# A change to a kernel

A Trainium2 kernel in raw Bass. Each change is traced through the code before it is run; then its result is given, and at the end why.

## The inputs

The reference program's inputs, by name, type and shape:

~~~text
L0_attn_X: float32 [2, 4096, 256]
L0_attn_W_in: float32 [1288, 256]
L0_attn_conv_w: float32 [768, 4]
L0_attn_conv_b: float32 [768]
L0_attn_dt_bias: float32 [8]
L0_attn_A_log: float32 [8]
L0_attn_D: float32 [8]
L0_attn_norm_w: float32 [512]
L0_attn_W_out: float32 [256, 512]
L0_ffn_gate_w: float32 [256, 64]
L0_ffn_shared_gate_w: float32 [256, 1]
L0_ffn_shared_gate_up_w: float32 [256, 1024]
L0_ffn_shared_down_w: float32 [512, 256]
L0_ffn_expert_gate_up_w: float32 [64, 256, 256]
L0_ffn_expert_down_w: float32 [64, 128, 256]
~~~

## The kernel

This version passes the check below. Parts that the changes do not touch are left out, as marked.

~~~python
import numpy as np
import concourse.bass as bass
from concourse import mybir
from concourse.alu_op_type import AluOpType as ALU
from contextlib import ExitStack
F32 = mybir.dt.float32
F32R = mybir.dt.float32r
BF16 = mybir.dt.bfloat16
U32 = mybir.dt.uint32
ACT = mybir.ActivationFunctionType
AX = mybir.AxisListType
P = 128
NB, LEN, DM = 2, 4096, 256
STEPS = LEN // P
TILES = NB * STEPS
TOK = NB * LEN
KD = DM // P
DI, NH, HD, NS = 512, 8, 64, 128
# ... lines 19 to 22 left out
KI = DI // P
EPS = 1e-5
NE, TOPK, CAP = 64, 8, 128
# ... lines 26 to 31 stand in the diff
            return i + d if inner or 0 <= i + d < STEPS else None
        self.cur, self.prev, self.prev2 = at(0), at(-1), at(-2)
        self.nxt, self.nxt2, self.far = at(1), at(2), at(5)
def is_number(j):
    return isinstance(j, int)
def plain(v):
    return v.bitcast(F32)
def follows(step):
    return not is_number(step) or step > 0
def pipeline(eng, iteration):
    first, last = 2, STEPS - 5
# ... lines 43 to 48 left out
def build(nc, x_d, w_in_d, conv_w_d, conv_b_d, dt_bias_d, a_log_d, d_d, norm_w_d, w_out_d,
# ... lines 50 to 55 left out
    with ctx:
        def sb(name, shape, dt=F32):
            return ctx.enter_context(nc.sbuf_tensor(name, shape, dt))
        phase = []
        def sem(name):
            if not phase:
                phase.append(ExitStack())
            phase.append(phase[0].enter_context(nc.semaphore(name)))
            return phase[-1]
        def end_phase():
            numbers = sorted(s.num for s in phase[1:])
# ... lines 67 to 77 left out
        def sems(name, n=2):
            return [sem(f"{name}{k}") for k in range(n)]
        x_all = sb("x_all", [P, NB, STEPS, DM])
        counts = sb("counts", [P, STEPS * P])
        shared_tanh = sb("shared_tanh", [P, NB, STEPS])
        identity = sb("identity", [P, P])
        upto = sb("upto", [P, P])
# ... lines 85 to 90 stand in the diff
        bank_w = ctx.enter_context(nc.psum_tensor("bank_w", [P, 512], F32))
        bank_ty = ctx.enter_context(nc.psum_tensor("bank_ty", [P, NB, 512], F32))
        bank_p = ctx.enter_context(nc.psum_tensor("bank_p", [P, NB, 512], F32))
        bank_s = ctx.enter_context(nc.psum_tensor("bank_s", [P, 2, 512], F32))
        memory = ExitStack()
        arena = [memory.enter_context(nc.sbuf_tensor("mamba_arena", [P, 21250], F32)), 0]
        def view(*shape):
            n = int(np.prod(shape))
            v = arena[0][:, arena[1]:arena[1] + n]
            arena[1] += n
            assert arena[1] <= arena[0].shape[1], arena[1]
            names = "abcd"[:len(shape)]
            if len(shape) > 1:
                v = v.rearrange(f"p ({' '.join(names)}) -> p {' '.join(names)}",
                                **{k: s for k, s in zip(names[1:], shape[1:])})
            return v
# ... lines 107 to 112 left out
        dt_bias = view(NB, NH)
        a_neg = view(NB, NH)
        d_skip = view(NH)
# ... lines 116 to 123 left out
        decay = view(NB, NH, P)
        cb = view(NB, P)
        b_tok = view(NB, NS)
        x_tok = view(NB, NH, HD)
        xdt = view(NB, NH, HD)
        xw = view(NB, NH, HD)
        y = view(NB, NH, HD)
        yt = view(NB, KI, P)
        state = view(NB, NH, HD)
# ... lines 133 to 137 left out
        decays = view(3, NB, NH)
        st_x, st_o, st_2 = view(NB, 6), view(NB, 6), view(NB, 6)
        mv_x, mv_o, mv_2 = view(NB, 2), view(NB, 2), view(NB, 2)
        ve_x, ve_o, ve_2 = view(NB), view(NB), view(NB)
# ... lines 142 to 148 stand in the diff
        expd = view(NB, NE)
        rest = view(NB, NE)
        picked = view(NB, NE)
        top_sum = view(NB)
        top_inv = view(NB)
        chosen = memory.enter_context(nc.sbuf_tensor("chosen", [P, NB, NE], BF16))
        def part(name, *shape):
            return memory.enter_context(nc.sbuf_tensor(name, [P, *shape], F32R))
# ... lines 157 to 164 stand in the diff
        s_sel = sem("s_sel")
        s_wload = sem("s_wload")
        s_wraw = sem("s_wraw")
# ... lines 168 to 173 stand in the diff
                for m, v in ((identity, 0.0), (upto, 1.0), (beyond, 1.0), (ones, 1.0), (minus_half, -0.5)):
                    nc.gpsimd.memset(m[:, :], v).then_inc(s_mem, 1)
                pool.wait_ge(s_mem, 5)
                nc.gpsimd.affine_select(out=identity[:, :], in_=identity[:, :], compare_op=ALU.not_equal,
                                        fill=1.0, base=0, pattern=[[-1, P]], channel_multiplier=1).then_inc(s_sel, 1)
                nc.gpsimd.affine_select(out=upto[:, :], in_=upto[:, :], compare_op=ALU.is_ge,
                                        fill=0.0, base=0, pattern=[[1, P]], channel_multiplier=-1).then_inc(s_sel, 1)
                nc.gpsimd.affine_select(out=beyond[:, :], in_=beyond[:, :], compare_op=ALU.is_gt,
                                        fill=0.0, base=0, pattern=[[-1, P]], channel_multiplier=1).then_inc(s_sel, 1)
            @block.vector
            def _(dve):
                nc.vector.memset(zeros[:, :], 0.0)
                nc.vector.memset(raw[:, :, :, 0:HALO], 0.0)
                nc.vector.memset(state, 0.0)
# ... lines 188 to 194 stand in the diff
                    nc.vector.tensor_scalar(w_out[:, k, :], w_out[:, k, :], norm_w[:, k, :], None, ALU.mult)
                nc.vector.tensor_scalar(conv_w, conv_w, 0.5, None, ALU.mult)
                nc.vector.tensor_scalar(conv_b, conv_b, 0.5, None, ALU.mult)
                dve.wait_ge(s_high, 1)
                nc.vector.tensor_tensor(w_in_lo[:, :, :], w_in_raw, plain(w_in_hi[:, :, :]), ALU.subtract)
                dve.wait_ge(s_alog, 1)
                nc.vector.tensor_scalar(a_neg, a_neg, -1.0, None, ALU.mult).then_inc(s_prep, 1)
            @block.scalar
            def _(act):
                act.wait_ge(s_wraw, 16 * 8)
                nc.scalar.activation(a_neg, a_neg, ACT.Exp).then_inc(s_alog, 1)
                act.wait_ge(s_wload, 16 * 4)
                nc.scalar.activation(w_in_hi[:, :, :], w_in_raw, ACT.Copy).then_inc(s_high, 1)
# ... lines 208 to 227 left out
        x_loaded = sem("x_loaded")
        x_norm_ready, xnt_turned, xnt_split = sem("x_norm_ready"), sem("xnt_turned"), sems("xnt_split")
        xbc_projected, raw_ready, halo_kept = sems("xbc_projected", 3), sems("raw_ready", 3), sem("halo_kept")
        tap_ready, conv_ready, tanh_x_ready = sems("tap_ready", 3), sems("conv_ready", 2), sems("tanh_x_ready", 2)
        conv_link = sem("conv_link")
        xbc_ready = sems("xbc_ready")
        z_projected, tanh_z_ready, gate_z_ready = sems("z_projected", 2), sems("tanh_z_ready", 2), sems("gate_z_ready", 2)
# ... lines 235 to 243 stand in the diff
        inter_ready, inter_skip, intra_done, y_sum, y_ready = sems("inter_ready", 2), sems("inter_skip", 2), sems("intra_done", 2), sems("y_sum", 2), sems("y_ready", 2)
        y_turned, yt_ready, squares_ready = sems("y_turned", 2), sems("yt_ready", 2), sems("squares_ready", 2)
        o_done, o_link, o_power, o_scale, o_applied, x2_ready = sem("o_done"), sem("o_link"), sem("o_power"), sem("o_scale"), sem("o_applied"), sem("x2_ready")
        ln1_link, ln1_power, ln1_scale, ln2_scale = sem("ln1_link"), sem("ln1_power"), sem("ln1_scale"), sem("ln2_scale")
        ln2_link, ln2_power, x2_norm_ready = sem("ln2_link"), sem("ln2_power"), sem("x2_norm_ready")
        x2_turned, x2t_ready = sem("x2_turned"), sem("x2t_ready")
        logits_done, logit_ready, max_ready, expd_ready = sem("logits_done"), sem("logit_ready"), sem("max_ready"), sem("expd_ready")
        route_link, chosen_ready, weights_ready = sem("route_link"), sem("chosen_ready"), sem("weights_ready")
        counts_done, counts_ready, count_kept, tanh_s_done = sem("counts_done"), sem("counts_ready"), sem("count_kept"), sem("tanh_s_done")
        tables_zeroed = sem("tables_zeroed")
        stored_rows, stored_xnt, stored_weights = sem("stored_rows"), sem("stored_xnt"), sem("stored_weights")
        LN, SOFT, ROUTE, TAP = 3, 7, 5, 4
        with nc.Block() as block:
            @block.sync
            def _(eng):
# ... lines 259 to 264 left out
                rows = (TOK + CAP) // P
                eng.dma_start(routed_d.rearrange("(p a) d -> p a d", p=P),
                              zeros[:, 0:DM].unsqueeze(1).broadcast_to([P, rows, DM])).then_inc(tables_zeroed, 16)
# ... lines 268 to 295 left out
            def _(eng):
                def transpose(out, in_):
                    return nc.tensor.transpose(out, in_, identity[:, :])
                def terms(x, w):
                    return [(n, k, x[i], w[j]) for n, (k, i, j) in
# ... lines 301 to 312 stand in the diff
                        eng.wait_ge(b_tok_ready, s.cur + 1)
                    for b in range(NB):
# ... lines 315 to 342 left out
                def project(s, g):
                    if g == 2:
                        eng.wait_ge(dt_taken, s.nxt + 1)
                        if s.cur is not None:
                            eng.wait_ge(cb_ready, s.cur + 1)
# ... lines 348 to 351 left out
                    bank = bank_m[:, :] if g == 2 else bank_ty[:, g, :]
# ... lines 353 to 356 left out
                                                    x[:, k].rearrange("p b t -> p (b t)"),
                                                    start=n == 0, stop=n == LAST)
# ... lines 359 to 367 stand in the diff
                            for c in range(KI):
                                last = transpose(bank_p[:, b, c * P:(c + 1) * P], xbc[:, c, b, :])
                            last.then_inc(x_turned[b], 1)
                    if s.nxt is not None:
                        eng.wait_ge(xnt_split[1], s.nxt + 1)
                        for b in range(NB):
                            for n, k, x, w in terms(xnt, w_in):
                                last = nc.tensor.matmul(bank_m[:, 304 + b * NH:304 + (b + 1) * NH], x[:, k, b, :],
                                                        w[:, k, DI + CONV:], start=n == 0, stop=n == LAST)
                        last.then_inc(dt_projected, 1)
                    if s.cur is not None:
                        eng.wait_ge(a_ready, s.cur + 1)
                        if s.nxt is None and follows(s.cur):
                            eng.wait_ge(inter_ready[1], s.cur)
                        a2 = sp["a"].rearrange("p b h -> p (b h)")
# ... lines 383 to 388 stand in the diff
                                                    start=True, stop=True)
# ... lines 390 to 402 stand in the diff
                        route(s)
                    if s.nxt is not None:
# ... lines 405 to 426 left out
                    if s.cur is not None:
                        for b in range(NB):
# ... lines 429 to 432 left out
                            else:
                                eng.wait_ge(cb_ready, s.cur + 1)
# ... lines 435 to 438 left out
                            bank = bank_m if b else bank_w
# ... lines 440 to 442 left out
                        for b in range(NB):
                            eng.wait_ge(x_tok_ready[b], s.cur + 1)
                            eng.wait_ge(xw_ready[b], s.cur + 1)
                            nc.tensor.matmul(bank_p[:, b, :], b_tok[:, b, :], xw[:, b].rearrange("p h d -> p (h d)"),
                                             start=True, stop=True).then_inc(update_done[b], 1)
                        for b in range(NB):
# ... lines 449 to 452 left out
                            eng.wait_ge(xdt_ready[b], s.cur + 1)
                            eng.wait_ge(mix_ready[b], s.cur + 1)
# ... lines 455 to 457 left out
                            last.then_inc(intra_done[b], 1)
                    if s.nxt2 is not None:
# ... lines 460 to 464 left out
                        for b in range(NB):
                            for k in range(KD):
                                last = transpose(bank_m[:, (k * NB + b) * P:(k * NB + b + 1) * P],
# ... lines 468 to 479 left out
            def _(eng):
                def flat(v):
                    return v.rearrange("p h d -> p (h d)")
                def copy(out, in_):
                    return nc.scalar.activation(out, in_, ACT.Copy)
                def activate_z(s, b):
# ... lines 486 to 488 left out
                    nc.scalar.activation(tanh_z[:, b, :], bank_p[:, b, :], ACT.Tanh,
                                         scale=0.5).then_inc(tanh_z_ready[b], 1)
                def take_raw(s, g):
# ... lines 492 to 494 left out
                    bank = bank_m[:, :] if g == 2 else bank_ty[:, g, :]
                    copy(raw[:, 2 * g:2 * g + 2, :, HALO:], bank.rearrange("p (c b t) -> p c b t", c=2, b=NB)
                         ).then_inc(raw_ready[g], 1)
                def newest_tap(s, g):
# ... lines 499 to 501 left out
                    for c in (2 * g, 2 * g + 1):
                        last = nc.scalar.activation(half[:, c], raw[:, c, :, HALO:], ACT.Identity,
                                                    bias=conv_b[:, c, :], scale=conv_w[:, c, TAPS - 1:TAPS])
                    last.then_inc(tap_ready[g], 1)
                def take_x(s, b):
                    eng.wait_ge(x_turned[b], s.cur + 1)
                    if follows(s.cur):
                        eng.wait_ge(inter_skip[b], s.cur)
# ... lines 510 to 519 stand in the diff
                    return last
                def iteration(s):
# ... lines 522 to 528 stand in the diff
                            eng.wait_ge(state_decayed[1], s.cur)
# ... lines 530 to 535 stand in the diff
                            eng.wait_ge(a_ready, s.nxt)
                        nc.scalar.activation(sp["u"], sp["nabs"], ACT.Exp).then_inc(dt_exp, 1)
                    if s.prev2 is not None:
                        eng.wait_ge(x2_turned, s.prev2 + 1)
                        if follows(s.prev2):
                            eng.wait_ge(logits_done, s.prev2)
                            eng.wait_ge(stored_xnt, 16 * s.prev2)
                        copy(x2t.rearrange("p k b t -> p (k b t)"), bank_w[:, :]).then_inc(x2t_ready, 1)
# ... lines 544 to 549 stand in the diff
                            eng.wait_ge(update_done[1], s.cur)
                        copy(b_tok.rearrange("p b n -> p (b n)"), bank_w[:, 256:512]).then_inc(b_tok_ready, 1)
                    if s.nxt is not None:
# ... lines 553 to 557 left out
                    if s.prev is not None:
                        for b in range(NB):
# ... lines 560 to 562 left out
                            copy(yt[:, b].rearrange("p c t -> p (c t)"), bank_ty[:, b, :]).then_inc(yt_ready[b], 1)
                    if s.nxt is not None:
                        newest_tap(s, 2)
                    if s.prev is not None:
# ... lines 567 to 569 left out
                        for b in range(NB):
                            if b:
                                eng.wait_ge(squares_ready[0], s.prev + 1)
                            nc.scalar.activation(squares, flat(y[:, b]), ACT.Square,
                                                 accum_out=square_sum[:, b:b + 1]).then_inc(squares_ready[b], 1)
                    if s.cur is not None:
                        decay_of(s, 1)
                    if s.prev2 is not None:
# ... lines 578 to 580 left out
                        for b in range(NB):
                            last = nc.scalar.activation(expd[:, b, :], logit[:, b, 0:NE], ACT.Exp,
                                                        bias=neg_max[:, b:b + 1])
                        last.then_inc(expd_ready, 1)
                        nc.scalar.activation(of_step(shared_tanh, s.prev2), logit[:, :, NE], ACT.Tanh,
                                             scale=0.5).then_inc(tanh_s_done, 1)
# ... lines 587 to 595 left out
                    if s.nxt is not None:
                        for g, (c0, c1) in enumerate(((0, 4), (4, 6))):
# ... lines 598 to 601 left out
                    if s.nxt2 is not None:
# ... lines 603 to 605 left out
                        copy(xnt_hi[:, :, :, :].rearrange("p k b t -> p (k b t)"), bank_m[:, :]).then_inc(xnt_split[0], 1)
# ... lines 607 to 615 left out
            def _(eng):
                def tt(out, a, b, op):
                    return nc.vector.tensor_tensor(out, a, b, op)
# ... lines 619 to 628 left out
                def tap(s, k, g):
# ... lines 630 to 635 left out
                    for c in range(c0, c1):
                        last = nc.vector.scalar_tensor_tensor(half[:, c], raw[:, c, :, k:k + P], conv_w[:, c, k:k + 1],
                                                              half[:, c], ALU.mult, ALU.add)
# ... lines 639 to 656 stand in the diff
                        stats(st_x, [x_now[:, b, :] for b in range(NB)], ln1_link)
                    if s.nxt2 is not None:
                        mean_var(st_x, mv_x, ln1_link, s.nxt2)
                    if s.nxt2 is not None:
                        eng.wait_ge(ln1_link, LN * s.nxt2 + 2)
                        if follows(s.nxt2):
# ... lines 663 to 671 stand in the diff
                            eng.wait_ge(softplus, SOFT * s.nxt)
                        tt(sp["x"], bank_m[:, 304:304 + NB * NH].rearrange("p (b h) -> p b h", b=NB), dt_bias,
                           ALU.add).then_inc(dt_taken, 1)
                    if s.nxt is not None:
                        eng.wait_ge(dt_taken, s.nxt + 1)
# ... lines 677 to 682 stand in the diff
                            eng.wait_ge(dt_ln, s.nxt)
                        nc.vector.tensor_scalar(sp["w"], sp["u"], 1.0, None, ALU.add).then_inc(softplus, 1)
                    if s.nxt is not None:
                        eng.wait_ge(softplus, SOFT * s.nxt + 2)
                        nc.vector.tensor_scalar(sp["d"], sp["w"], -1.0, None, ALU.add).then_inc(softplus, 1)
                    if s.cur is not None:
                        mix(s, 0)
                    if s.nxt is not None:
                        eng.wait_ge(dt_ln, s.nxt + 1)
                        eng.wait_ge(softplus, SOFT * s.nxt + 3)
                        nc.vector.scalar_tensor_tensor(sp["num"], sp["d"], 0.0, sp["ln"], ALU.is_equal, ALU.add)
                        nc.vector.scalar_tensor_tensor(sp["den"], sp["d"], 0.0, sp["d"], ALU.is_equal, ALU.add).then_inc(softplus, 1)
                        eng.wait_ge(softplus, SOFT * s.nxt + 4)
                        tt(sp["q"], sp["num"], sp["u"], ALU.mult)
                        nc.vector.reciprocal(sp["inv"], sp["den"]).then_inc(softplus, 1)
                        eng.wait_ge(softplus, SOFT * s.nxt + 5)
                        tt(sp["sp"], sp["q"], sp["inv"], ALU.mult).then_inc(softplus, 1)
                    if s.nxt2 is not None:
# ... lines 701 to 703 left out
                        nc.vector.scalar_tensor_tensor(shift_x, mv_x[:, :, 0], -1.0, rs_x, ALU.mult, ALU.mult).then_inc(ln1_scale, 1)
                    if s.nxt is not None:
                        eng.wait_ge(softplus, SOFT * s.nxt + 6)
# ... lines 707 to 719 stand in the diff
                            eng.wait_ge(tanh_s_done, s.prev2)
                        nc.vector.tensor_copy(logit.rearrange("p b e -> p (b e)"),
# ... lines 722 to 724 left out
                    if s.prev2 is not None:
# ... lines 726 to 731 left out
                        nc.vector.tensor_scalar(neg_max, top8[:, :, 0], -1.0, None, ALU.mult).then_inc(max_ready, 1)
# ... lines 733 to 738 left out
                        tt(chosen[:, :, :], rest, logit[:, :, 0:NE], ALU.not_equal).then_inc(chosen_ready, 1)
                    if s.nxt is not None:
                        tap(s, 0, 1)
                    if s.prev2 is not None:
# ... lines 743 to 745 left out
                        nc.vector.tensor_scalar(counts[:, bass.ds(s.prev2 * P, P)], bank_w[:, 0:P], count_now[:, :], None,
                                                ALU.add).then_inc(counts_ready, 1)
                    if s.nxt is not None:
                        tap(s, 1, 0)
                    if s.prev is not None:
                        for b in range(NB):
                            eng.wait_ge(squares_ready[b], s.prev + 1)
                        nc.vector.tensor_scalar(eps_o, square_sum, EPS / DI, 4 * EPS * EPS, ALU.mult, ALU.add)
                    if s.prev is not None:
# ... lines 755 to 758 left out
                        tt(ve_o, mv_o[:, :, 1], eps_o, ALU.add).then_inc(o_link, 1)
                    if s.cur is not None:
                        mix(s, 1)
                    if s.prev is not None:
# ... lines 763 to 765 left out
                        nc.vector.scalar_tensor_tensor(shift_o, mv_o[:, :, 0], -1.0, rs_o, ALU.mult, ALU.mult).then_inc(o_scale, 1)
                    if s.cur is not None:
                        for b in range(NB):
# ... lines 769 to 773 left out
                            tt(y[:, b], bank[:, :].rearrange("p (h d) -> p h d", h=NH),
                               decays[:, 0, b, :].unsqueeze(2).broadcast_to([P, NH, HD]), ALU.mult).then_inc(inter_ready[b], 1)
                        for b in range(NB):
                            eng.wait_ge(update_done[b], s.cur + 1)
                            eng.wait_ge(state_decayed[b], s.cur + 1)
                            tt(state[:, b], bank_p[:, b, :].rearrange("p (h d) -> p h d", h=NH), state[:, b],
                               ALU.add).then_inc(state_ready[b], 1)
# ... lines 781 to 784 left out
                    if s.prev2 is not None:
                        eng.wait_ge(expd_ready, s.prev2 + 1)
                        eng.wait_ge(chosen_ready, s.prev2 + 1)
                        tt(picked, expd, chosen[:, :, :], ALU.mult).then_inc(route_link, 1)
# ... lines 789 to 792 left out
                    if s.prev2 is not None:
                        eng.wait_ge(route_link, ROUTE * s.prev2 + 3)
                        nc.vector.tensor_reduce(top_sum, picked, AX.X, ALU.add).then_inc(route_link, 1)
                    if s.prev is not None:
# ... lines 797 to 799 left out
                        nc.vector.tensor_scalar(ve_2, mv_2[:, :, 1], EPS, None, ALU.add).then_inc(ln2_link, 1)
# ... lines 801 to 805 left out
                    if s.prev2 is not None:
# ... lines 807 to 809 left out
                        tt(weights, picked, top_inv.unsqueeze(2).broadcast_to([P, NB, NE]), ALU.mult).then_inc(weights_ready, 1)
# ... lines 811 to 815 left out
                    if s.prev is not None:
# ... lines 817 to 819 left out
                        nc.vector.scalar_tensor_tensor(shift_2, mv_2[:, :, 0], -1.0, rs_2, ALU.mult, ALU.mult).then_inc(ln2_scale, 1)
# ... lines 821 to 825 left out
                    if s.nxt2 is not None:
                        eng.wait_ge(xnt_split[0], s.nxt2 + 1)
                        tt(xnt_lo[:, :, :, :].rearrange("p k b t -> p (k b t)"), bank_m[:, :],
                           plain(xnt_hi[:, :, :, :]).rearrange("p k b t -> p (k b t)"), ALU.subtract).then_inc(xnt_split[1], 1)
# ... lines 830 to 834 left out
                def silu(s, g):
# ... lines 836 to 839 left out
                    nc.vector.scalar_tensor_tensor(
                        xbc[:, c0:c1].rearrange("p c b t -> p (c b t)"),
                        tanh_x[:, c0:c1].rearrange("p c b t -> p (c b t)"), 1.0,
                        half[:, c0:c1].rearrange("p c b t -> p (c b t)"), ALU.add, ALU.mult).then_inc(xbc_ready[g], 1)
                def add_intra(s, b):
                    eng.wait_ge(intra_done[b], s.cur + 1)
                    eng.wait_ge(inter_skip[b], s.cur + 1)
                    tt(y[:, b], bank_ty[:, b, :].rearrange("p (h d) -> p h d", h=NH), y[:, b],
                       ALU.add).then_inc(y_sum[b], 1)
                def gate(s, b):
# ... lines 850 to 852 left out
                    nc.vector.scalar_tensor_tensor(gate_z[:, b, :], tanh_z[:, b, :], 1.0, bank_p[:, b, :],
                                                   ALU.add, ALU.mult).then_inc(gate_z_ready[b], 1)
                pipeline(eng, iteration)
            @block.gpsimd
            def _(eng):
                def tt(out, a, b, op):
                    return nc.gpsimd.tensor_tensor(out, a, b, op)
                def per_head(v):
                    return v.unsqueeze(2).broadcast_to([P, NH, HD])
# ... lines 862 to 878 stand in the diff
                            if follows(s.cur):
                                eng.wait_ge(update_done[b], s.cur)
                            tt(xw[:, b], xdt[:, b], per_head(decays[:, 1, b, :]), ALU.mult).then_inc(xw_ready[b], 1)
                            tt(x_tok[:, b], x_tok[:, b], per_head(d_skip), ALU.mult).then_inc(skip_ready[b], 1)
                    if s.nxt2 is not None:
# ... lines 884 to 891 stand in the diff
                        for b in range(NB):
                            eng.wait_ge(read_done[b], s.cur + 1)
                            if follows(s.cur):
                                eng.wait_ge(state_ready[b], s.cur)
                            tt(state[:, b], state[:, b], per_head(decays[:, 2, b, :]), ALU.mult).then_inc(state_decayed[b], 1)
                    if s.prev is not None:
                        eng.wait_ge(o_applied, s.prev + 1)
                        x_now = of_step(x_all, s.prev)
                        tt(x_now, x_now, o_norm, ALU.add).then_inc(x2_ready, 1)
                    if s.cur is not None:
                        for b in range(NB):
                            eng.wait_ge(inter_ready[b], s.cur + 1)
                            eng.wait_ge(skip_ready[b], s.cur + 1)
                            tt(y[:, b], y[:, b], x_tok[:, b], ALU.add).then_inc(inter_skip[b], 1)
# ... lines 906 to 909 left out
                    if s.cur is not None:
                        for b in range(NB):
                            eng.wait_ge(y_sum[b], s.cur + 1)
                            eng.wait_ge(gate_z_ready[b], s.cur + 1)
                            flat = y[:, b].rearrange("p h d -> p (h d)")
                            tt(flat, flat, gate_z[:, b, :], ALU.mult).then_inc(y_ready[b], 1)
                pipeline(eng, iteration)
        end_phase()
        memory.close()
        arena[:] = sb("experts_arena", [P, 21800]), 0
# ... lines 920 to 936 left out
        rows = view(2, ROW)
# ... lines 938 to 959 left out
        carry_matrix, carry_moved, carry_ready, counts_total = sem("carry_matrix"), sem("carry_moved"), sem("carry_ready"), sem("counts_total")
        ends_kept, ends_compared, chunks_counted, chunks_kept = sem("ends_kept"), sem("ends_compared"), sem("chunks_counted"), sem("chunks_kept")
        tables_out, iotas, row_ready = sem("tables_out"), sem("iotas"), sem("row_ready")
        row_copied, counts_gathered, offset_ready, token_ready = sem("row_copied"), sems("counts_gathered"), sem("offset_ready"), sem("token_ready")
        gather_copied, rows_gathered, scatter_copied, added = sem("gather_copied"), sems("rows_gathered"), sem("scatter_copied"), sem("added")
        rows_turned, rows_t_ready, weight_kept = sem("rows_turned"), sem("rows_t_ready"), sem("weight_kept")
        wgu_loaded, wdown_loaded, xt_loaded = sems("wgu_loaded"), sems("wdown_loaded"), sem("xt_loaded")
        up_e_done, tanh_e_done, act_e_half, act_e_ready, down_e_done, out_e_ready = (
            sem("up_e_done"), sem("tanh_e_done"), sem("act_e_half"), sem("act_e_ready"), sem("down_e_done"), sem("out_e_ready"))
        up_s_done, tanh_s_ready, act_s_half, act_s_ready = sems("up_s_done", 4), sems("tanh_s_ready", 4), sems("act_s_half", 4), sems("act_s_ready", 4)
        wsgu_loaded, wsdown_loaded = sem("wsgu_loaded"), sem("wsdown_loaded")
        sgu_split, sdown_split = sems("sgu_split"), sems("sdown_split")
        xt_split, act_s_full, act_hi_ready = sems("xt_split"), sems("act_s_full", 4), sems("act_hi_ready", 4)
        down_s_done, gate_s_ready, shared_ready = sem("down_s_done"), sem("gate_s_ready"), sem("shared_ready")
# ... lines 974 to 991 left out
        with nc.Block() as block:
# ... lines 993 to 1020 left out
            def _(eng):
# ... lines 1022 to 1075 left out
                def add(m):
                    nc.gpsimd.indirect_dma_start(routed_d[:, :], bass.IndirectOffsetOnAxis(scatter_now[:, m:m + 1], 0),
                                                 out_e[:, m, :], None, compute_op=ALU.add).then_inc(added, 16)
# ... lines 1079 to 1083 left out
            def _(eng):
                nc.vector.memset(carry_from[:, 0:NE], 0.0)
                nc.vector.tensor_copy(carry_from[:, NE:P], identity[:, 0:NE]).then_inc(carry_matrix, 1)
# ... lines 1087 to 1090 left out
                nc.vector.tensor_scalar(ends, counts[:, P - 1::P], carry, None, ALU.add).then_inc(ends_kept, 1)
# ... lines 1092 to 1102 left out
                nc.vector.scalar_tensor_tensor(row_of[:, :], chunk_of, float(NE), expert, ALU.mult, ALU.add).then_inc(row_ready, 1)
                eng.wait_ge(sgu_split[0], 1)
                nc.vector.tensor_tensor(wsgu_lo[:, :, :], wsgu_raw, plain(wsgu_hi[:, :, :]), ALU.subtract).then_inc(sgu_split[1], 1)
                eng.wait_ge(sdown_split[0], 1)
                nc.vector.tensor_tensor(wsdown_lo[:, :, :], wsdown_raw, plain(wsdown_hi[:, :, :]), ALU.subtract).then_inc(sdown_split[1], 1)
                def activate_shared(q, c):
# ... lines 1109 to 1111 left out
                    nc.vector.scalar_tensor_tensor(act_s[:, c], tanh_s[:, c], 1.0, half_up[c][:, 0:256],
                                                   ALU.add, ALU.mult).then_inc(act_s_half[c], 1)
                    eng.wait_ge(act_s_half[c], q + 1)
                    nc.vector.tensor_tensor(act_s[:, c], act_s[:, c], half_up[c][:, 256:512],
                                            ALU.mult).then_inc(act_s_full[c], 1)
                def low_shared(q, c):
# ... lines 1118 to 1120 left out
                    nc.vector.tensor_tensor(act_lo[:, c], act_s[:, c], plain(act_hi[:, c]),
                                            ALU.subtract).then_inc(act_s_ready[c], 1)
                def low_xt(q):
# ... lines 1124 to 1126 left out
                    nc.vector.tensor_tensor(xt_lo[:, :, :], xt, plain(xt_hi[:, :, :]), ALU.subtract).then_inc(xt_split[1], 1)
                def place(q):
# ... lines 1129 to 1137 left out
                    nc.vector.tensor_tensor(token_of[:, bass.ds(2 * q, 2)], offset, first_of[:, bass.ds(2 * q, 2)],
                                            ALU.add).then_inc(token_ready, 1)
# ... lines 1140 to 1148 left out
                def iteration(q, inner):
                    if has(q, inner):
# ... lines 1151 to 1154 left out
                        nc.vector.tensor_scalar(gate_s, of_step(shared_tanh, q), 1.0, 0.25, ALU.add, ALU.mult).then_inc(gate_s_ready, 1)
# ... lines 1156 to 1168 left out
                        nc.vector.scalar_tensor_tensor(act_e, tanh_e, 1.0, up[:, :, 0, :], ALU.add, ALU.mult).then_inc(act_e_half, 1)
                        eng.wait_ge(act_e_half, q + 1)
                        nc.vector.tensor_tensor(act_e, act_e, up[:, :, 1, :], ALU.mult).then_inc(act_e_ready, 1)
# ... lines 1172 to 1250 left out
            def _(eng):
                def tanh_shared(q, c):
# ... lines 1253 to 1255 left out
                    nc.scalar.activation(tanh_s[:, c], half_up[c][:, 0:256], ACT.Tanh, scale=0.5).then_inc(tanh_s_ready[c], 1)
# ... lines 1257 to 1275 left out
                def iteration(q, inner):
                    if has(q, inner):
# ... lines 1278 to 1291 left out
                        nc.scalar.activation(tanh_e, up_e.rearrange("p (m f j) -> p m f j", m=2, f=2)[:, :, 0, :], ACT.Tanh,
                                             scale=0.5).then_inc(tanh_e_done, 1)
# ... lines 1294 to 1299 left out
                    if has(q, inner):
# ... lines 1301 to 1313 left out
                        for m in range(2):
                            last = nc.scalar.activation(out_e[:, m, :], down_e[:, m * DM:(m + 1) * DM], ACT.Copy,
                                                        scale=slot_weight[:, m:m + 1])
# ... lines 1317 to 1351 left out
        with nc.Block() as block:
# ... lines 1353 to 1395 left out
            def _(eng):
                def normalise(g, r, u):
                    eng.wait_ge(f_scale, g + 1)
                    flat = routed[:, u].rearrange("p b s d -> p (b s) d")
# ... lines 1400 to 1436 left out
~~~

## The check

Each version is built for the chip and then run in the instruction-level simulator with its race detector on. The run must end, and the outputs must be finite and agree with the reference within bounds. A version can fail by a data race, a semaphore race, a deadlock, NaN or inf, wrong values, a read of memory that it has not written, or a refusal by the build. The simulator fills memory that was never written with NaN and refuses most reads of bytes that still belong to an earlier tile.

## Change 1, to the kernel above

~~~diff
--- before.py
+++ after.py
@@ -26,6 +26,8 @@
 FI, FS = 128, 512
 ROW = DM + NE
 NEVER = -3.0e38
+HALF = P // 2
+BOUND, GRID, BURIED = 128.0, 12288.0, 32768.0
 class Steps:
     def __init__(self, i, inner=False):
         def at(d):
@@ -85,6 +87,8 @@
         beyond = sb("beyond", [P, P])
         ones = sb("ones", [P, P])
         upto_bf = sb("upto_bf", [P, P], BF16)
+        identity_bf = sb("identity_bf", [P, P], BF16)
+        later_bf = sb("later_bf", [P, P], BF16)
         count_now = sb("count_now", [P, 1])
         minus_half = sb("minus_half", [P, NB])
         bank_m = ctx.enter_context(nc.psum_tensor("bank_m", [P, 512], F32))
@@ -142,7 +146,7 @@
         rs_x, rs_o, rs_2 = view(NB), view(NB), view(NB)
         shift_o, square_sum, eps_o = view(NB), view(NB), view(NB)
         shift_x, shift_2 = view(NB), view(NB)
-        sp = {k: view(NB, NH) for k in ("x", "nabs", "u", "w", "d", "ln", "num", "den", "q", "inv", "sp", "dt", "a", "a_hi", "a_lo")}
+        sp = {k: view(NB, NH) for k in ("x", "nabs", "u", "w", "d", "ln", "num", "den", "q", "inv", "sp", "dt", "a", "a_grid")}
         logit = view(NB, NE + 1)
         top8 = view(NB, TOPK)
         neg_max = view(NB)
@@ -157,8 +161,11 @@
         E_IN = 2 * DI + 2 * NS + NH
         w_in_hi, w_in_lo = part("w_in_hi", KD, E_IN), part("w_in_lo", KD, E_IN)
         xnt_hi, xnt_lo = part("xnt_hi", KD, NB, P), part("xnt_lo", KD, NB, P)
-        seg_hi, seg_lo = part("seg_hi", NB, NH, P), part("seg_lo", NB, NH, P)
-        beyond_r = part("beyond_r", P)
+        run_moving = part("run_moving", NH, P)
+        run_fixed = part("run_fixed", NB, P)
+        head_of = memory.enter_context(nc.sbuf_tensor("head_of", [P, NH], F32))
+        run_parts = memory.enter_context(nc.sbuf_tensor("run_parts", [P, 2, NB, 2, 2 * NH], F32))
+        steps_a = memory.enter_context(nc.sbuf_tensor("steps_a", [P, NB, 2, NH], F32))
         w_in_raw = arena[0][:, setup_start:setup_start + KD * E_IN].rearrange("p (k e) -> p k e", k=KD)
         zeros = memory.enter_context(nc.sbuf_tensor("zeros", [P, ROW], F32))
         s_mem = sem("s_mem")
@@ -168,6 +175,7 @@
         s_alog = sem("s_alog")
         s_prep = sem("s_prep")
         s_high = sem("s_high")
+        s_head = sem("s_head")
         with nc.Block() as block:
             @block.gpsimd
             def _(pool):
@@ -188,7 +196,16 @@
                 nc.vector.memset(count_now[:, :], 0.0)
                 dve.wait_ge(s_sel, 3)
                 nc.vector.tensor_copy(upto_bf[:, :], upto[:, :])
-                nc.vector.tensor_copy(beyond_r[:, :], beyond[:, :])
+                nc.vector.tensor_copy(identity_bf[:, :], identity[:, :])
+                nc.vector.tensor_scalar(later_bf[:, :], beyond[:, :], -BURIED, None, ALU.mult)
+                nc.vector.tensor_reduce(head_of[:, :], identity[:, :].rearrange("p (m h) -> p h m", h=NH), AX.X,
+                                        ALU.add).then_inc(s_head, 1)
+                nc.vector.memset(plain(run_fixed[:, :, :]), 0.0).then_inc(s_head, 1)
+                dve.wait_ge(s_head, 2)
+                for b in range(NB):
+                    nc.vector.tensor_copy(run_fixed[32 * b:32 * b + 32, b, :], ones[32 * b:32 * b + 32, :])
+                nc.vector.tensor_scalar(run_moving[HALF:P, :, :], head_of[HALF:P, :].unsqueeze(2).broadcast_to([HALF, NH, P]),
+                                        -1.0, None, ALU.mult)
                 dve.wait_ge(s_wraw, 16 * 8)
                 nc.vector.tensor_copy(w_gate[:, :, NE], w_sgate)
                 for k in range(KI):
@@ -235,9 +252,10 @@
         dt_projected, dt_taken, dt_exp, dt_ln = sem("dt_projected"), sem("dt_taken"), sem("dt_exp"), sem("dt_ln")
         softplus = sem("softplus")
         a_ready, a_split = sem("a_ready"), sem("a_split")
+        run_split, run_turned, run_ready = sem("run_split"), sem("run_turned"), sem("run_ready")
         sums_done, decays_ready = sem("sums_done"), sem("decays_ready")
         cb_done, cb_ready, b_tok_ready = sem("cb_done"), sem("cb_ready"), sem("b_tok_ready")
-        seg_in_ready, seg_done, exp_ready, mix_ready = sems("seg_in_ready", 2), sems("seg_done", 2), sems("exp_ready", 2), sems("mix_ready", 2)
+        seg_done, exp_ready, mix_ready = sems("seg_done", 2), sems("exp_ready", 2), sems("mix_ready", 2)
         x_turned, x_tok_ready, xdt_ready, xw_ready = sems("x_turned", 2), sems("x_tok_ready", 2), sems("xdt_ready", 2), sems("xw_ready", 2)
         skip_ready = sems("skip_ready", 2)
         read_done, state_decayed, update_done, state_ready = sems("read_done", 2), sems("state_decayed", 2), sems("update_done", 2), sems("state_ready", 2)
@@ -301,12 +319,14 @@
                             enumerate((k, i, j) for k in range(KD) for i, j in ((0, 0), (0, 1), (1, 0)))]
                 xnt, w_in, LAST = (xnt_hi, xnt_lo), (w_in_hi, w_in_lo), 3 * KD - 1
                 def seg(s, b):
-                    eng.wait_ge(seg_in_ready[b], s.cur + 1)
+                    eng.wait_ge(run_ready, s.cur + 1)
                     for q in range(2):
-                        for n, seg_in in enumerate((seg_hi, seg_lo)):
-                            last = nc.tensor.matmul(bank_s[:, q, :], beyond_r[:, :],
-                                                    seg_in[:, b, 4 * q:4 * q + 4, :].rearrange("p h t -> p (h t)"),
-                                                    start=n == 0, stop=n == 1)
+                        nc.tensor.matmul(bank_s[:, q, :], run_fixed[:, b, :],
+                                         run_moving[:, 4 * q:4 * q + 4, :].rearrange("p h t -> p (h t)"),
+                                         start=True, stop=False)
+                        last = nc.tensor.matmul(bank_s[:, q, :], identity_bf[:, :],
+                                                later_bf[:, :].unsqueeze(1).broadcast_to([P, 4, P]),
+                                                start=False, stop=True)
                     last.then_inc(seg_done[b], 1)
                 def route(s):
                     if s.cur is not None:
@@ -359,9 +379,6 @@
                     last.then_inc(xbc_projected[g], 1)
                 def iteration(s):
                     if s.cur is not None:
-                        if follows(s.cur):
-                            eng.wait_ge(exp_ready[1], s.cur)
-                        seg(s, 0)
                         eng.wait_ge(xbc_ready[0], s.cur + 1)
                         for b in range(NB):
                             eng.wait_ge(gate_z_ready[b], s.cur + 1)
@@ -383,6 +400,9 @@
                         for q, mask in enumerate((upto, beyond, ones)):
                             nc.tensor.matmul(bank_m[:, 256 + q * NB * NH:256 + (q + 1) * NB * NH], mask[:, :], a2,
                                              start=True, stop=True)
+                        eng.wait_ge(a_split, 3 * s.cur + 3)
+                        nc.tensor.matmul(bank_m[:, 320:320 + 4 * NH], upto[:, :], steps_a[:, :, :, :].rearrange("p b k h -> p (b k h)"),
+                                         start=True, stop=True)
                         eng.wait_ge(xbc_ready[1], s.cur + 1)
                         for b in range(NB):
                             last = nc.tensor.matmul(bank_m[:, b * P:(b + 1) * P], xbc[:, 4, b, :], xbc[:, 5, b, :],
@@ -390,13 +410,21 @@
                         last.then_inc(cb_done, 1)
                     if s.nxt is not None:
                         project(s, 0)
+                    if s.cur is not None:
+                        eng.wait_ge(run_split, 2 * s.cur + 2)
+                        if follows(s.cur):
+                            eng.wait_ge(mix_ready[1], s.cur)
+                        transpose(bank_s[:, 1, 0:P], run_parts[:, :, :, :, :].rearrange("p d b k h -> p (d b k h)")
+                                  ).then_inc(run_turned, 1)
                     if s.prev2 is not None:
                         turn_x2(s)
+                    if s.cur is not None:
+                        seg(s, 0)
                     if s.nxt is not None:
                         project(s, 1)
                     if s.cur is not None:
                         turn_b(s)
-                        eng.wait_ge(exp_ready[0], s.cur + 1)
+                        eng.wait_ge(mix_ready[0], s.cur + 1)
                         seg(s, 1)
                     if s.prev2 is not None:
                         eng.wait_ge(x2t_ready, s.prev2 + 1)
@@ -510,10 +538,8 @@
                     copy(flat(x_tok[:, b]), bank_p[:, b, :]).then_inc(x_tok_ready[b], 1)
                 def decay_of(s, b):
                     eng.wait_ge(seg_done[b], s.cur + 1)
-                    if follows(s.cur):
-                        eng.wait_ge(intra_done[b], s.cur)
-                    nc.scalar.activation(flat(decay[:, b]), bank_s[:, :, :].rearrange("p q f -> p (q f)"),
-                                         ACT.Exp).then_inc(exp_ready[b], 1)
+                    both = bank_s[:, :, :].rearrange("p q f -> p (q f)")
+                    nc.scalar.activation(both, both, ACT.Exp).then_inc(exp_ready[b], 1)
                 def normalise(out, x, shift, scale):
                     for b in range(NB):
                         last = nc.scalar.activation(out[:, b, :], x[b], ACT.Identity, bias=shift[:, b:b + 1], scale=scale[:, b:b + 1])
@@ -522,7 +548,6 @@
                     if s.cur is not None:
                         take_x(s, 0)
                         take_x(s, 1)
-                        decay_of(s, 0)
                         eng.wait_ge(cb_done, s.cur + 1)
                         if follows(s.cur):
                             eng.wait_ge(inter_ready[1], s.cur)
@@ -530,6 +555,19 @@
                             eng.wait_ge(xw_ready[1], s.cur)
                         nc.scalar.activation(decays.rearrange("p q b h -> p (q b h)"), bank_m[:, 256:256 + 3 * NB * NH],
                                              ACT.Exp).then_inc(decays_ready, 1)
+                        if follows(s.cur):
+                            eng.wait_ge(mix_ready[1], s.cur)
+                        copy(cb.rearrange("p b t -> p (b t)"), bank_m[:, 0:256]).then_inc(cb_ready, 1)
+                        eng.wait_ge(run_turned, s.cur + 1)
+                        if follows(s.cur):
+                            eng.wait_ge(seg_done[1], s.cur)
+                        for b in range(NB):
+                            rows = slice(HALF + 32 * b, HALF + 32 * b + 32)
+                            copy(run_fixed[rows, b, :], bank_s[rows, 1, 0:P])
+                        for h in range(NH):
+                            last = nc.scalar.activation(run_moving[0:HALF, h, :], bank_s[0:HALF, 1, 0:P], ACT.Copy,
+                                                        scale=head_of[0:HALF, h:h + 1])
+                        last.then_inc(run_ready, 1)
                     if s.nxt is not None:
                         eng.wait_ge(softplus, SOFT * s.nxt + 1)
                         if follows(s.nxt):
@@ -544,6 +582,8 @@
                     if s.nxt is not None:
                         eng.wait_ge(softplus, SOFT * s.nxt + 2)
                         nc.scalar.activation(sp["ln"], sp["w"], ACT.Ln).then_inc(dt_ln, 1)
+                    if s.cur is not None:
+                        decay_of(s, 0)
                     if s.cur is not None:
                         eng.wait_ge(sums_done, s.cur + 1)
                         if follows(s.cur):
@@ -639,18 +679,12 @@
                     last.then_inc(conv_ready[g] if k == TAPS - 2 else conv_link, 1)
                 def mix(s, b):
                     eng.wait_ge(exp_ready[b], s.cur + 1)
+                    if follows(s.cur):
+                        eng.wait_ge(intra_done[b], s.cur)
                     eng.wait_ge(cb_ready, s.cur + 1)
-                    tt(decay[:, b], decay[:, b], cb[:, b, :].unsqueeze(1).broadcast_to([P, NH, P]),
-                       ALU.mult).then_inc(mix_ready[b], 1)
+                    tt(decay[:, b], bank_s[:, :, :].rearrange("p q (h t) -> p (q h) t", t=P),
+                       cb[:, b, :].unsqueeze(1).broadcast_to([P, NH, P]), ALU.mult).then_inc(mix_ready[b], 1)
                 def iteration(s):
-                    if s.cur is not None:
-                        for b in range(NB):
-                            eng.wait_ge(x_tok_ready[b], s.cur + 1)
-                            if follows(s.cur):
-                                eng.wait_ge(intra_done[b], s.cur)
-                                eng.wait_ge(xw_ready[b], s.cur)
-                            tt(xdt[:, b], x_tok[:, b], sp["dt"][:, b, :].unsqueeze(2).broadcast_to([P, NH, HD]),
-                               ALU.mult).then_inc(xdt_ready[b], 1)
                     if s.nxt2 is not None:
                         eng.wait_ge(x_loaded, 16 * s.nxt2 + 16)
                         x_now = of_step(x_all, s.nxt2)
@@ -663,9 +697,13 @@
                             eng.wait_ge(ln1_power, s.nxt2)
                         nc.vector.tensor_scalar(ve_x, mv_x[:, :, 1], EPS, None, ALU.add).then_inc(ln1_link, 1)
                     if s.cur is not None:
-                        eng.wait_ge(decays_ready, s.cur + 1)
-                        tt(cb, bank_m[:, 0:256].rearrange("p (b t) -> p b t", b=NB),
-                           upto[:, :].unsqueeze(1).broadcast_to([P, NB, P]), ALU.mult).then_inc(cb_ready, 1)
+                        eng.wait_ge(cb_ready, s.cur + 1)
+                        if follows(s.cur):
+                            eng.wait_ge(run_turned, s.cur)
+                        sums = bank_m[:, 320:320 + 4 * NH].rearrange("p (b k) -> p b k", b=NB).unsqueeze(1).broadcast_to([P, 2, NB, 2 * NH])
+                        nc.vector.tensor_copy(run_parts[:, :, :, 0, :].bitcast(F32R), sums).then_inc(run_split, 1)
+                        eng.wait_ge(run_split, 2 * s.cur + 1)
+                        tt(run_parts[:, :, :, 1, :], sums, run_parts[:, :, :, 0, :], ALU.subtract).then_inc(run_split, 1)
                     if s.nxt is not None:
                         eng.wait_ge(dt_projected, s.nxt + 1)
                         if follows(s.nxt):
@@ -677,6 +715,14 @@
                         if follows(s.nxt):
                             eng.wait_ge(dt_exp, s.nxt)
                         nc.vector.scalar_tensor_tensor(sp["nabs"], sp["x"], -1.0, sp["x"], ALU.mult, ALU.min).then_inc(softplus, 1)
+                    if s.cur is not None:
+                        for b in range(NB):
+                            eng.wait_ge(x_tok_ready[b], s.cur + 1)
+                            if follows(s.cur):
+                                eng.wait_ge(intra_done[b], s.cur)
+                                eng.wait_ge(xw_ready[b], s.cur)
+                            tt(xdt[:, b], x_tok[:, b], sp["dt"][:, b, :].unsqueeze(2).broadcast_to([P, NH, HD]),
+                               ALU.mult).then_inc(xdt_ready[b], 1)
                     if s.nxt is not None:
                         eng.wait_ge(dt_exp, s.nxt + 1)
                         if follows(s.nxt):
@@ -707,13 +753,15 @@
                         nc.vector.scalar_tensor_tensor(sp["dt"], sp["x"], 0.0, sp["sp"], ALU.max, ALU.add).then_inc(softplus, 1)
                         eng.wait_ge(softplus, SOFT * s.nxt + 7)
                         if s.cur is not None:
-                            eng.wait_ge(seg_in_ready[1], s.cur + 1)
                             eng.wait_ge(cb_done, s.cur + 1)
                         tt(sp["a"], sp["dt"], a_neg, ALU.mult).then_inc(a_ready, 1)
                         eng.wait_ge(a_ready, s.nxt + 1)
-                        nc.vector.tensor_copy(sp["a_hi"].bitcast(F32R), sp["a"]).then_inc(a_split, 1)
-                        eng.wait_ge(a_split, 2 * s.nxt + 1)
-                        tt(sp["a_lo"], sp["a"], sp["a_hi"], ALU.subtract).then_inc(a_split, 1)
+                        nc.vector.tensor_scalar(sp["a_grid"], sp["a"], -BOUND, GRID, ALU.max, ALU.add).then_inc(a_split, 1)
+                        eng.wait_ge(a_split, 3 * s.nxt + 1)
+                        nc.vector.tensor_scalar(steps_a[:, :, 0, :], sp["a_grid"], -GRID, None, ALU.add).then_inc(a_split, 1)
+                        eng.wait_ge(a_split, 3 * s.nxt + 2)
+                        nc.vector.scalar_tensor_tensor(steps_a[:, :, 1, :], sp["a"], -BOUND, steps_a[:, :, 0, :],
+                                                       ALU.max, ALU.subtract).then_inc(a_split, 1)
                     if s.prev2 is not None:
                         eng.wait_ge(logits_done, s.prev2 + 1)
                         if follows(s.prev2):
@@ -862,17 +910,8 @@
                 def power(out, in_, link, done, j):
                     eng.wait_ge(link, LN * j + LN)
                     tt(out, in_, minus_half[:, :], ALU.pow).then_inc(done, 1)
-                def spread(s, j, b):
-                    eng.wait_ge(a_split, 2 * j + 2)
-                    if follows(j):
-                        eng.wait_ge(seg_done[b], j)
-                    for seg_in, a in ((seg_hi, sp["a_hi"]), (seg_lo, sp["a_lo"])):
-                        last = tt(seg_in[:, b], upto[:, :].unsqueeze(1).broadcast_to([P, NH, P]),
-                                  a[:, b, :].unsqueeze(2).broadcast_to([P, NH, P]), ALU.mult)
-                    last.then_inc(seg_in_ready[b], 1)
                 def iteration(s):
                     if s.cur is not None:
-                        spread(s, s.cur, 1)
                         eng.wait_ge(decays_ready, s.cur + 1)
                         for b in range(NB):
                             eng.wait_ge(xdt_ready[b], s.cur + 1)
@@ -884,8 +923,6 @@
                         if follows(s.nxt2):
                             eng.wait_ge(x_norm_ready, s.nxt2)
                         power(rs_x, ve_x, ln1_link, ln1_power, s.nxt2)
-                    if s.nxt is not None:
-                        spread(s, s.nxt, 0)
                     if s.prev is not None:
                         power(rs_o, ve_o, o_link, o_power, s.prev)
                     if s.cur is not None:
~~~

### Trace

1. Hunks in order.
 - Constants HALF=64, BOUND=128, GRID=12288, BURIED=32768.
 - New SBUF `identity_bf`, `later_bf`; `sp` loses `a_hi`, `a_lo` and gains `a_grid`.
 - `seg_hi`, `seg_lo`, `beyond_r` go; `run_moving`, `run_fixed`, `head_of`, `run_parts`, `steps_a` come.
 - Setup: `s_head`, fills of the new tensors.
 - Semaphores: `run_split`, `run_turned`, `run_ready` in, `seg_in_ready` out.
 - PE: new `seg`, a matmul into `bank_m` 320:352, a transpose into `bank_s[:, 1, 0:P]`, seg(0) moved later, seg(1) waits on `mix_ready[0]`.
 - ACT: exp in place in `bank_s`, `cb` copy, copies into `run_fixed` and `run_moving`, `decay_of(s, 0)` moved.
 - DVE: `mix` reads `bank_s`; masked cb removed; run split; xdt moved; three `a_split` ops.
 - Pool: `spread` removed.

2. Space. Per partition 2·8192+512 = 16896 bytes leave. Added: 4096+1024+32+512+128 plus 512 for the two bf16 tensors, 6304. The arena use drops by 16 floats. Room grows.

3. Setup. `upto`, `beyond` and `identity` are complete at `s_sel` 3, and `ones` was done before Pool's `wait_ge(s_mem, 5)`. `head_of` and the zero fill each raise `s_head`; `wait_ge(s_head, 2)` stands before the overwrites of `run_fixed` and the read of `head_of`. Start partitions are 0, 32 and 64, inputs matching outputs. Is every byte written? `run_fixed` is zeroed throughout; `run_moving` 64:128 is filled here, 0:64 by ACT before `run_ready`. The zero fill uses a plain fp32 view of an F32R tensor; zero has the same value in either format. Whether the builder objects to such a writer the Trainium skill does not say.

4. Meaning. `upto[k,j]` is 1 for j≥k, so the new matmul gives inclusive running sums at column b·16+k·8+h. Transposed rows are d·64+b·32+part·16+k·8+h, so row mod 8 is the head. `head_of[p,h]` sums identity[p, m·8+h], which is 1 when p mod 8 = h. For b=1: `run_fixed` rows 32:64 are ones against `run_moving` sum[t]; rows 96:128 hold sum[s] against -1. The output is sum[t]-sum[s], the old sum over s<k≤t.

5. Does the lost `upto` mask on `cb` let s>t through? `beyond[s,t]` is 1 for s>t; identity times `later_bf` adds -32768, exact in bf16. The clipped sums differ by at most 128·128=16384, so the exponent is at most -16384 and exp gives 0. A finite `cb` times 0 is 0. The mask is replaced correctly.

6. Precision. a+12288 lies in [12160, 12288], where fp32 spacing is 2^-10. The coarse part is a multiple of 2^-10 whose sum reaches at most 16384, 24 bits, exact. The remainder is kept apart in `steps_a[..,1,..]`. The high part is rounded by the F32R write, then subtracted from the fp32 sums. Clipping at -128 changes only factors already near exp(-128). No visible value error.

7. Accumulation flags. The F32R matmul has start=True over all 512 columns of one bank; the bf16 one has start=False over the same columns. The bits are set by the first, so the second adds. By the Trainium skill's PSUM page, start clears the bank's bits, not its data; the `bank_m` groups are each finished before the next, so old columns survive.

8. Operands. The DVE subtraction has `sums` in PSUM and `run_parts` in SBUF, one PSUM tensor input; `mix` likewise has `bank_s` plus SBUF `cb`. Shapes: `sums` [P,2,2,16] matches `run_parts[:, :, :, 0, :]`. `bank_s` strides 512 and 128 merge into 8 heads. The ACT write to PSUM is fp32. All four-byte and aligned.

9. `bank_m`, middle trip c=5. PE finishes sums, 320:352 and cb, then `cb_done`=6. ACT reads 256:304 then 0:256 and raises `cb_ready` to 6. DVE waits `cb_ready` 6, then reads 320:352 twice, then 304:320. ACT and DVE reads are thus apart. Can PE overwrite early? PE waits `run_split` 2·5+2=12 before the transpose, ahead of `project(s, 2)`, which also waits `dt_taken` and `cb_ready`. Columns 304:320 end where 320 begins. On the last trip no `nxt` exists, yet the `run_split` wait still precedes the reuse as `bank_m if b else bank_w`.

10. `bank_s`, c=5. Transpose waits `mix_ready[1]` 5, the last reader of trip 4. ACT waits `run_turned` 6, reads bank 1, raises `run_ready`. seg(0) waits `run_ready` 6. Exp(0) waits `seg_done[0]`, mix(0) waits `exp_ready[0]`, seg(1) waits `mix_ready[0]` 6, exp(1) and mix(1) follow likewise. At c=0 the follows waits drop and nothing is pending. Every handover between engines has a wait.

11. WAR on the new SBUF. `run_parts`: `run_turned`≥c. `run_fixed`/`run_moving`: `seg_done[1]`≥c. `cb`: `mix_ready[1]`≥c, and mix(1) is after mix(0) in the strict FIFO. `decay`: `intra_done[b]`≥c moved into `mix`. `steps_a` and `sp["a"]`: DVE waits `cb_done` c+1, which PE reaches only after `a_split` 3c+3 and both matmuls. RAW on DVE: `a_split` 3j+1, 3j+2, and `run_split` 2c+1.

12. Removed waits. `seg_in_ready[1]` guarded Pool's reads of the halves, which are gone. `exp_ready[1]` before seg(0) is superseded by `mix_ready[1]` before the transpose. `decays_ready` before DVE's `bank_m` read is covered because `cb_ready` follows it on ACT. Each awaited semaphore has increments from one engine only: `a_split` and `run_split` DVE, `run_turned` PE, `run_ready` and `cb_ready` ACT.

13. Cycle? PE: cb_done, project 0, run_split, transpose, seg(0), project 1, turn_b, mix_ready[0]. ACT: cb, run_turned, run_ready, dt_exp, x2t, ln, exp(0). DVE: cb_ready, run_split, dt_taken, nabs, xdt, dt_exp, w, d, mix(0). ACT's dt_exp needs nabs, which precedes DVE's wait on it; ln needs w, before mix(0); exp(0) needs seg(0), which itself waits only for ACT's earlier `run_ready`. x2t needs `x2_turned`, issued before seg(0). Pool's xw needs xdt, now still before `ln1_scale`. No cycle appears. Waits inside `project` (lines 348 to 351) and `turn_x2` are left out.

14. The moved xdt reads `sp["dt"]` of c; the write for c+1 comes later on DVE, after softplus increments of ops issued behind xdt. `x_tok` is rescaled by Pool only after `xdt_ready`. This holds.

15. Weighing: no printed line leads to a failure. The riskiest new access is the reuse of `bank_s` for transpose, in-place exp and direct mix read, closed by `eng.wait_ge(mix_ready[1], s.cur)` and `eng.wait_ge(mix_ready[0], s.cur + 1)`. What remains open is a build objection to the plain zero fill of an F32R operand, and the unseen waits. The forecast is a pass.

Verdict before the run: it passes the check (chance of passing: 77 in 100).

### Result

The version passed the check. It also gave the right result on a Trainium2 chip.

## Why change 1 passed

A near version deadlocked:

~~~text
DeadlockException: Deadlock detected!
simulate(): machine quiescent with 7 timeline(s) still parked — deadlock:
  The program has branches, so an instruction said to be still to come may never run.
  Core 0: DVE is stuck at I-2767 (EventSemaphore, just before kernel.py:656): exp_ready0 (Sem153) is 0 and must be >= 1. Nothing found on this core adds to it.
  Core 0: SP is stuck at I-166 (EventSemaphore, just before kernel.py:306): x2_norm_ready (Sem203) is 0 and must be >= 1. ACT I-1991 (Activation, kernel.py:545) would add 1, but comes 78 instructions after I-1881, where ACT is stuck; 7 more instructions would add to it.
[cut]
~~~

From that version to this one:

~~~diff
--- before.py
+++ after.py
@@ -584,4 +584,6 @@
                         nc.scalar.activation(sp["ln"], sp["w"], ACT.Ln).then_inc(dt_ln, 1)
                     if s.cur is not None:
+                        decay_of(s, 0)
+                    if s.cur is not None:
                         eng.wait_ge(sums_done, s.cur + 1)
                         if follows(s.cur):
@@ -684,12 +686,4 @@
                        cb[:, b, :].unsqueeze(1).broadcast_to([P, NH, P]), ALU.mult).then_inc(mix_ready[b], 1)
                 def iteration(s):
-                    if s.cur is not None:
-                        for b in range(NB):
-                            eng.wait_ge(x_tok_ready[b], s.cur + 1)
-                            if follows(s.cur):
-                                eng.wait_ge(intra_done[b], s.cur)
-                                eng.wait_ge(xw_ready[b], s.cur)
-                            tt(xdt[:, b], x_tok[:, b], sp["dt"][:, b, :].unsqueeze(2).broadcast_to([P, NH, HD]),
-                               ALU.mult).then_inc(xdt_ready[b], 1)
                     if s.nxt2 is not None:
                         eng.wait_ge(x_loaded, 16 * s.nxt2 + 16)
@@ -722,4 +716,12 @@
                             eng.wait_ge(dt_exp, s.nxt)
                         nc.vector.scalar_tensor_tensor(sp["nabs"], sp["x"], -1.0, sp["x"], ALU.mult, ALU.min).then_inc(softplus, 1)
+                    if s.cur is not None:
+                        for b in range(NB):
+                            eng.wait_ge(x_tok_ready[b], s.cur + 1)
+                            if follows(s.cur):
+                                eng.wait_ge(intra_done[b], s.cur)
+                                eng.wait_ge(xw_ready[b], s.cur)
+                            tt(xdt[:, b], x_tok[:, b], sp["dt"][:, b, :].unsqueeze(2).broadcast_to([P, NH, HD]),
+                               ALU.mult).then_inc(xdt_ready[b], 1)
                     if s.nxt is not None:
                         eng.wait_ge(dt_exp, s.nxt + 1)
~~~

The easiest place to break is the single chain through `bank_s`, which now carries the transposed running sums, then seg, then the in-place exp, then the read by `mix`. The rule comes from the code: `mix` waits `exp_ready[0]`, and the only instruction that raises it is `decay_of(s, 0)` on ACT. The change takes that call from its old place ahead of the `cb_done` wait and puts it after the `dt_ln` activation. There, `seg(s, 0)` itself waits only for the earlier `run_ready`, and the DVE work that ACT needs first, the `run_split` ops, `nabs` and `w` included, precedes `mix(s, 0)`.

The near version lacks that re-added call. Its message says DVE is stuck because `exp_ready0` is 0 and must be at least 1, and "Nothing found on this core adds to it". Without it `mix(s, 0)` never raises `mix_ready[0]`, so PE cannot pass `eng.wait_ge(mix_ready[0], s.cur + 1)` to reach `seg(s, 1)`. ACT's and SP's stops are likely consequences; the message does not name ACT's wait.

Against overwriting, `eng.wait_ge(mix_ready[1], s.cur)` holds the transpose until the previous step's mix has read the banks, and `mix_ready[0]` does so within the step. Removing either wait was not run.

The trace in hindsight. The forecast was right. Step 10 decided it, following transpose, `run_ready`, seg(0), exp(0), mix(0), seg(1) through `bank_s`; step 13 placed exp(0) in ACT's order and found no cycle. Recounted and correct: 16896 bytes freed against 6304 added, `run_split` 12 at c=5, spacing 2^-10 and the 24-bit sum.

Step 9 puts the `run_split` wait "ahead of `project(s, 2)`", whose call is not printed; step 13 leaves open waits inside `project` and `turn_x2`. The pass settles for the checker those unseen waits and step 3's doubt about the plain zero fill of the F32R tensor; the chip run separately gave the right result.

To carry over. When a producer call moves within one engine's program, check that it still stands exactly once per step for each semaphore element awaited elsewhere, and that nothing it must wait for sits behind its own consumer.
